# A change to a kernel

A Trainium2 kernel in raw Bass. Each change is traced through the code before it is run; then its result is given, and at the end why.

## The inputs

The reference program's inputs, by name, type and shape:

~~~text
x: float32 [32, 32, 512]
ctx_1024: float32 [32, 257, 512]
mask_Bx1xS2_if1: int32 [32, 1, 257]
L0_xattn_Wq: float32 [512, 512]
L0_xattn_bq: float32 [512]
L0_xattn_Wk: float32 [512, 512]
L0_xattn_bk: float32 [512]
L0_xattn_Wv: float32 [512, 512]
L0_xattn_bv: float32 [512]
L0_xattn_Wo: float32 [512, 512]
L0_xattn_bo: float32 [512]
L0_attn_qkv_weights: float32 [512, 1536]
L0_ffn_q_w: float32 [512, 512]
L0_ffn_q_b: float32 [512]
L0_ffn_k_w: float32 [512, 256]
L0_ffn_k_b: float32 [256]
L0_ffn_v_w: float32 [512, 256]
L0_ffn_v_b: float32 [256]
L0_ffn_o_w: float32 [512, 512]
L0_ffn_o_b: float32 [512]
L0_ffn_router_w: float32 [512, 8]
L0_ffn_router_b: float32 [8]
L0_ffn_w1: float32 [8, 512, 1024]
L0_ffn_b1: float32 [8, 1024]
L0_ffn_w2: float32 [8, 1024, 512]
L0_ffn_b2: float32 [8, 512]
L1_attn_Wq: float32 [2, 128, 512]
L1_attn_Wk: float32 [128, 512]
L1_attn_Wv: float32 [128, 512]
L1_attn_Wo: float32 [512, 256]
L1_ffn_router_w: float32 [8, 512]
L1_ffn_w1: float32 [8, 512, 2048]
L1_ffn_w2: float32 [8, 2048, 512]
~~~

## The kernel

This version passes the check below. Parts that the changes do not touch are left out, as marked.

~~~python
from contextlib import ExitStack
import numpy as np
import concourse.bass as bass
from concourse import mybir
F32 = mybir.dt.float32
F32R = mybir.dt.float32r
I32 = mybir.dt.int32
U32 = mybir.dt.uint32
ALU = mybir.AluOpType
ACT = mybir.ActivationFunctionType
X = mybir.AxisListType.X
ds = bass.ds
P = 128
B, S, D = 32, 32, 512
# ... lines 15 to 18 left out
NB = P // S
SL = 4
H, DH = 16, 32
G = 4
LAT, KPH = 256, 16
E = 8
ST = 2 * B * S // P + E - 1
F0, F1 = 1024, 2048
HS = 128
# ... lines 28 to 32 left out
for _name, _n in (("ident", P), ("ones", P), ("before", P), ("eye_tile", T * 32),
                  ("causal", S), ("cos", HS), ("sin", HS), ("block_causal", P),
# ... lines 35 to 39 left out
def tables():
# ... lines 41 to 47 left out
    theta = np.float32(10000.0) ** (np.float32(-2.0) * np.arange(0, HS, 2, dtype=np.float32) / np.float32(HS))
# ... lines 49 to 75 left out
class Core:
    def __init__(self, nc, ctx, A):
        self.nc, self.A = nc, A
        self.sb = lambda name, shape, dt=F32: ctx.enter_context(nc.sbuf_tensor(name, shape, dt))
        self.x = self.sb("x", [P, T, D])
        self.rows = self.sb("rows", [P, T, D])
# ... lines 82 to 88 left out
        dram = lambda name, rows: nc.dram_tensor(name, [rows, D], F32, kind="Internal").ap()
        self.rows_out = dram("rows_out", (T + 1) * P)
        self.sums = [dram(f"sums{n}", (T + 1) * P) for n in range(2)]
        self.v_last = nc.dram_tensor("v_last", [B, D], F32, kind="Internal").ap()
# ... lines 93 to 95 left out
def phase_cross0(nc, core):
# ... lines 97 to 100 left out
    with ExitStack() as ctx:
        sb = lambda name, shape, dt=F32: ctx.enter_context(nc.sbuf_tensor("c0_" + name, shape, dt))
        sem = semaphores(nc, ctx, "c0_")
        pb = lambda name, banks: ctx.enter_context(nc.psum_tensor("c0_" + name, [P, banks, 512], F32))
        wq, wo = sb("wq", [P, K, D]), sb("wo", [P, K, D])
        wk, wv = core.rows[:, 0:K, :], core.rows[:, K:2 * K, :]
        wkh, wkl, wvh, wvl = (sb(n, [P, K, D], F32R) for n in ("wkh", "wkl", "wvh", "wvl"))
        zero = sb("zero", [P, D])
        bq, bk = sb("bq", [P, G]), sb("bk", [P, G])
        bv, bo = sb("bv", [P, D]), sb("bo", [P, D])
# ... lines 111 to 118 left out
        xn = sb("xn", [P, D])
# ... lines 120 to 122 left out
        v = sb("v", [P, 2, 2, D])
        vlast = sb("vlast", [B, D])
# ... lines 125 to 129 left out
        o = sb("o", [P, D])
        oT = sb("oT", [P, K, P])
        KV = pb("KV", 3)
        SC = pb("SC", 2)
# ... lines 134 to 170 left out
        def _(sp):
# ... lines 172 to 204 left out
            for spare in (core.rows_out, *core.sums):
# ... lines 206 to 256 left out
        def _(dve):
# ... lines 258 to 296 left out
            dve.tensor_tensor(klast[:].rearrange("p b g -> p g b"), SC[:, 0, 0:G * B].rearrange("p (g b) -> p g b", g=G),
# ... lines 298 to 307 left out
            def tile(j, first=False, last=False):
# ... lines 309 to 313 left out
                for b in range(NB):
                    i, s = NB * j + b, b % 2
                    more = not (last and b == NB - 1)
                    for hf in range(2):
                        heads = slice(2 * hf, 2 * hf + 2)
                        dve.drain()
                        dve.wait_ge(scores_ready, 2 * i + hf + 1)
                        dve.scalar_tensor_tensor(sm[:, s, heads, :], SC[:, :, 0:SK], float(DH) ** -0.5,
# ... lines 322 to 324 left out
                        dve.tensor_reduce(nmax[:, s, heads], sm[:, s, heads, :], X, ALU.max, negate=True)\
# ... lines 326 to 360 left out
        def _(act):
# ... lines 362 to 365 left out
            def copy_t(out, u, bank):
                act.wait_ge(t_ready, u)
                act.activation(out, TB[:, bank, 0:out.free_size()], ACT.Copy).then_inc(t_free[bank], 1)
            def high_ctx(r, loads, slot, e):
                act.wait_ge(ctx_in[r], 16 * loads)
                act.activation(ctxh[:, slot, :, e, :], raw[:, r], ACT.Copy).then_inc(ctx_high, 1)
            act.wait_ge(wk_in, 16)
            act.activation(wkh[:], wk, ACT.Copy).then_inc(w_high, 1)
# ... lines 374 to 376 left out
            act.activation(wvh[:], wv, ACT.Copy).then_inc(w_high, 1)
# ... lines 378 to 410 left out
        def _(pe):
            def free(bank, v):
# ... lines 413 to 418 left out
            def make_q(v):
                free(0, v)
# ... lines 421 to 435 left out
            def scores(i, b, hf):
                pe.wait_ge(masked, 2 * i + hf + 1)
                pe.sem_inc(scores_begun, 1)
                for g in range(G):
                    for r in range(2 * hf, 2 * hf + 2):
                        rows = slice(S * r, S * r + S)
                        op = pe.matmul(SC[S * g:S * g + S, r % 2, 0:SK], qT[rows, g, b, :], kT[rows, b // 2, b % 2, g, :],
# ... lines 443 to 458 left out
            for g in range(G):
                for k in range(K):
                    op = pe.matmul(SC[:, 0, B * g:B * g + B], wk[:, k, P * g:P * g + P], lastT[:, k, :],
# ... lines 462 to 467 left out
            def turn(j, n):
                free(n % 2, USES // 2 * j + n // 2)
# ... lines 470 to 475 left out
            def output(j, n):
                turn(j, n)
                free(0, USES // 2 * j + (n - 1) // 2 + 1)
# ... lines 479 to 486 left out
            def tile(j, first=False, last=False):
                for b in range(NB):
                    i, s = NB * j + b, b % 2
                    slot = (b // 2 + 1) % 2
                    keys, values = not (last and b >= 2), not (last and b == NB - 1)
# ... lines 492 to 516 left out
                    if values:
# ... lines 518 to 526 left out
                    if values:
# ... lines 528 to 547 left out
def phase_self0(nc, core):
    A, x, tab = core.A, core.x, core.tab
    with ExitStack() as ctx:
# ... lines 551 to 554 left out
        CHUNKS = ("Q", "K", "V", "LQK", "LV", "OUT")
        DEEP = {c: K for c in CHUNKS} | {"OUT": 2}
        WIDE = {c: D for c in CHUNKS} | {"LV": LAT}
        raw = {c: sb("raw" + c, [P, DEEP[c], WIDE[c]]) for c in CHUNKS}
        high = {c: sb("high" + c, [P, DEEP[c], WIDE[c]], F32R) for c in CHUNKS}
        low = {c: sb("low" + c, [P, DEEP[c], WIDE[c]], F32R) for c in CHUNKS}
        latb, latob = sb("latb", [P, LC]), sb("latob", [P, D])
# ... lines 562 to 564 left out
        xn = [sb(f"xn{n}", [P, D]) for n in range(2)]
        xh, xl = ([sb(f"{a}{n}", [P, K, P], F32R) for n in range(2)] for a in ("xh", "xl"))
        qT, kn, vn = sb("qT", [P, H, 32]), sb("kn", [P, D]), sb("vn", [P, D])
# ... lines 568 to 575 left out
        SC = [ctx.enter_context(nc.psum_tensor(f"s0_SC{n}", [P, 512], F32)) for n in range(2)]
        PV = ctx.enter_context(nc.psum_tensor("s0_PV", [P, 512], F32))
        PIECES = {c: K if c in "QKV" else 1 for c in CHUNKS}
        chunk_in = {c: [sem(f"in{c}{i}") for i in range(PIECES[c])] for c in CHUNKS}
        chunk_high, chunk_low = {c: sem("high" + c) for c in CHUNKS}, {c: sem("low" + c) for c in CHUNKS}
        biases_in, mhalf_set, rows_stored = sem("biases_in"), sem("mhalf_set"), sem("rows_stored")
        var_ready, rstd_ready, xn_ready, xh_ready = ([sem(f"{a}{n}") for n in range(2)] for a in ("var_ready", "rstd_ready", "xn_ready", "xh_ready"))
        made, free = ([sem(f"{a}{n}") for n in range(5)] for a in ("made", "free"))
# ... lines 584 to 590 left out
        BANK = {"Q": 0, "K": 1, "V": 2, "XT1": 3, "LQK": 4, "LV": 0, "AOT": 1, "XT0": 2, "OUT": 3, "LG": 1, "ROWST": 4}
        ORDER = (("Q", 0), ("K", 0), ("V", 0), ("XT1", 1), ("LQK", 1), ("AOT", 2), ("XT0", -1), ("LV", 1), ("OUT", 2), ("LG", 4), ("ROWST", 3))
        LAST_ORDERS = {T + 1: (("LG", 4), ("ROWST", 3), ("AOT", 2), ("LG", 3), ("OUT", 2)), T + 2: (("ROWST", 3), ("LG", 3))}
        PERIODS = range(-1, T + 1)
        place, counts = {}, [0] * 5
        for j in range(-1, T + 3):
            for name, lag in LAST_ORDERS.get(j, ORDER):
                if 0 <= j - lag < T:
                    counts[BANK[name]] += 1
                    place[name, j - lag] = (BANK[name], counts[BANK[name]])
        def bank(name, t):
            return R[:, place[name, t][0], :]
        def wait_made(eng, name, t):
            eng.wait_ge(made[place[name, t][0]], place[name, t][1])
        def wait_read(eng, name, t):
            eng.wait_ge(free[place[name, t][0]], place[name, t][1])
        def piece(a, c, i):
            return a[c][:, i:i + 1, :] if PIECES[c] > 1 else a[c][:]
        def is_tile(t):
            return 0 <= t < T
        block = ctx.enter_context(nc.Block())
        @block.sync
        def _(sp):
            for c in ("Q", "K", "V"):
                n = "QKV".index(c)
                for k in range(K):
                    sp.dma_start(raw[c][:, k, :], A["wqkv"][P * k:P * k + P, D * n:D * n + D]).then_inc(chunk_in[c][k], 16)
# ... lines 618 to 629 left out
        def _(pool):
# ... lines 631 to 636 left out
            def low_chunk(c):
                pool.wait_ge(chunk_high[c], 1)
                pool.tensor_tensor(piece(low, c, 0), piece(raw, c, 0), piece(high, c, 0).bitcast(F32), ALU.subtract).then_inc(chunk_low[c], 1)
# ... lines 640 to 650 left out
        def _(dve):
            by_head = lambda a: a.rearrange("p (h k) -> p h k", h=H)
            flat = lambda a: a.rearrange("p h k -> p (h k)")
# ... lines 654 to 667 left out
            def low_x(n, t):
                dve.wait_ge(xh_ready[n], t + 1)
                dve.tensor_tensor(xl[n][:].rearrange("p k n -> p (k n)"), bank(f"XT{n}", t),
                                  xh[n][:].rearrange("p k n -> p (k n)").bitcast(F32), ALU.subtract)\
                   .then_inc(free[place[f"XT{n}", t][0]], 1)
            def low_chunk(c, first=0, last=K):
                for i in range(first, last):
                    dve.wait_ge(chunk_high[c], i + 1)
                    dve.tensor_tensor(piece(low, c, i), piece(raw, c, i), piece(high, c, i).bitcast(F32), ALU.subtract)\
                       .then_inc(chunk_low[c], 1)
            def add_heads(t):
                dve.wait_ge(pv_made[0], t + 1)
                dve.drain()
                dve.tensor_tensor(hm[:], by_head(PV[:]), ri[0][:].unsqueeze(2).to_broadcast([P, H, DH]), ALU.mult).then_inc(heads_read, 1)
                dve.drain()
                dve.tensor_tensor(x[:, t, :], x[:, t, :], flat(hm[:]), ALU.add)
                variance(1, t)
            def query_T(t):
                wait_made(dve, "Q", t)
                dve.transpose(flat(qT[:]), bank("Q", t)).then_inc(free[place["Q", t][0]], 1)
            def latent_heads(t):
                dve.wait_ge(pv_made[1], t + 1)
                dve.drain()
                dve.tensor_tensor(ao[:].rearrange("p (h k) -> p h k", h=H), PV[:, 0:LAT].rearrange("p (h k) -> p h k", h=H),
                                  ri[1][:].unsqueeze(2).to_broadcast([P, H, KPH]), ALU.mult).then_inc(ao_ready, 1)
            def latent_query_key(t):
# ... lines 694 to 699 left out
                dve.tensor_tensor(lkn[:], bank("LQK", t)[:, LAT:2 * LAT], latb[:, LAT:2 * LAT], ALU.add)\
                   .then_inc(free[place["LQK", t][0]], 1)
                dve.drain()
                dve.transpose(flat(lqT[:]), flat(qpad[:]))
                dve.transpose(lkT[:], lkn[:]).then_inc(lqT_ready, 1)
            def latent_value(t):
                wait_made(dve, "LV", t)
                dve.tensor_tensor(lvn[:], bank("LV", t)[:, 0:LAT], latb[:, 2 * LAT:LC], ALU.add).then_inc(free[place["LV", t][0]], 1)
            def shift0(t):
                dve.wait_ge(sc_made[0], t + 1)
                dve.scalar_tensor_tensor(sm[0][:], by_head(SC[0][:]), float(DH) ** -0.5,
# ... lines 711 to 715 left out
            def shift1(t):
                dve.wait_ge(sc_made[1], t + 1)
                dve.tensor_reduce(nm[1][:], by_head(SC[1][:]), X, ALU.max, negate=True)
                dve.drain()
                dve.tensor_tensor(sm[1][:], by_head(SC[1][:]), nm[1][:].unsqueeze(2).to_broadcast([P, H, S]), ALU.add)\
                   .then_inc(shifted[1], 1)
            def exps(n, t):
                dve.wait_ge(exp_done[n], t + 1)
                dve.transpose(flat(pT[n][:]), flat(sm[n][:])).then_inc(pT_ready[n], 1)
# ... lines 725 to 727 left out
            def low_ao(t):
                dve.wait_ge(aoh_ready, t + 1)
                dve.tensor_tensor(aol[:].rearrange("p k n -> p (k n)"), bank("AOT", t)[:, 0:LAT],
                                  aoh[:].rearrange("p k n -> p (k n)").bitcast(F32), ALU.subtract).then_inc(free[place["AOT", t][0]], 1)
            def output(t):
                wait_made(dve, "OUT", t)
                dve.tensor_tensor(core.rows[:, t, :], bank("OUT", t), latob[:], ALU.add).then_inc(free[place["OUT", t][0]], 1)
            def logits(t):
                wait_made(dve, "LG", t)
                dve.tensor_tensor(lg[:, t, :], bank("LG", t)[:, 0:E], rb[:], ALU.add).then_inc(free[place["LG", t][0]], 1)
            for j in PERIODS:
# ... lines 739 to 777 left out
                if is_tile(j - 4):
                    logits(j - 4)
                if is_tile(j - 1):
                    exps(1, j - 1)
            logits(T - 3)
            latent_heads(T - 1)
            low_ao(T - 1)
            logits(T - 2)
            output(T - 1)
            logits(T - 1)
# ... lines 788 to 799 left out
        def _(act):
            def high_chunk(c, first=0, last=None):
                for i in range(first, last or PIECES[c]):
                    act.wait_ge(chunk_in[c][i], 16)
                    act.activation(piece(high, c, i), piece(raw, c, i), ACT.Copy).then_inc(chunk_high[c], 1)
            def copy(name, t, out):
                wait_made(act, name, t)
                act.activation(out, bank(name, t), ACT.Copy).then_inc(free[place[name, t][0]], 1)
            def high_x(n, t):
                wait_made(act, f"XT{n}", t)
                act.activation(xh[n][:].rearrange("p k n -> p (k n)"), bank(f"XT{n}", t), ACT.Copy).then_inc(xh_ready[n], 1)
            def high_ao(t):
                wait_made(act, "AOT", t)
                act.activation(aoh[:].rearrange("p k n -> p (k n)"), bank("AOT", t)[:, 0:LAT], ACT.Copy).then_inc(aoh_ready, 1)
# ... lines 814 to 816 left out
            def rows_T(t):
                wait_made(act, "ROWST", t)
                act.activation(rowsT[:].rearrange("p k n -> p (k n)"), bank("ROWST", t), ACT.Copy).then_inc(free[place["ROWST", t][0]], 1)
            for j in PERIODS:
                if is_tile(j):
                    if j == 0:
                        high_chunk("V")
                    copy("K", j, kn[:])
                    copy("V", j, vn[:])
# ... lines 826 to 843 left out
                if is_tile(j - 3):
                    rows_T(j - 3)
            rows_T(T - 2)
            high_ao(T - 1)
            rows_T(T - 1)
# ... lines 849 to 851 left out
        def _(pe):
            def open_bank(name, t):
                b, n = place[name, t]
                if n > 1:
                    pe.wait_ge(free[b], n - 1)
            def transposes(name, t, src, count):
# ... lines 858 to 860 left out
                op.then_inc(made[place[name, t][0]], 1)
            def project(name, t, i, x_high, x_low, low_ready):
# ... lines 863 to 869 left out
                if i < 2 * deep:
                    op = pe.matmul(out, x_high[:, i // 2, :], (low, high)[i % 2][name][:, i // 2, :], start=(i == 0), stop=False)
                else:
                    op = pe.matmul(out, x_low[:, i - 2 * deep, :], high[name][:, i - 2 * deep, :], start=False, stop=(i == 3 * deep - 1))
                if i == 3 * deep - 1:
                    op.then_inc(made[place[name, t][0]], 1)
            def self_project(name, t, i):
                if name == "Q" and i == 0:
                    pe.wait_ge(xh_ready[0], t + 1)
                project(name, t, i, xh[0], xl[0], lambda: wait_read(pe, "XT0", t))
            def latent_project(name, t, i):
                if name == "LQK" and i == 0:
                    pe.wait_ge(xh_ready[1], t + 1)
                project(name, t, i, xh[1], xl[1], lambda: wait_read(pe, "XT1", t))
# ... lines 884 to 887 left out
            def heads(out, w, h, lhs, rhs, done):
                for b in range(NB):
                    rows = slice(S * b, S * b + S)
                    op = pe.matmul(out[rows, w * h:w * h + w], lhs[rows, h, :], rhs(rows), start=(h == 0), stop=(h == H - 1),
                                   skip_group_check=True)
                if h == H - 1:
                    op.then_inc(done, 1)
            def scores(t, h):
# ... lines 896 to 900 left out
                heads(SC[0], 32, h, qT, lambda rows: kn[rows, 32 * h:32 * h + 32], sc_made[0])
            def sums(t, h):
                if h == 0:
                    wait_read(pe, "V", t)
                    pe.wait_ge(pT_ready[0], t + 1)
                    if t > 1:
                        pe.wait_ge(ao_ready, t - 1)
                heads(PV, 32, h, pT[0], lambda rows: vn[rows, 32 * h:32 * h + 32], pv_made[0])
            def latent_scores(t, h):
# ... lines 910 to 913 left out
                heads(SC[1], 32, h, lqT, lambda rows: lkT[rows, 32 * (h // 2):32 * (h // 2) + 32], sc_made[1])
            def latent_sums(t, h):
# ... lines 916 to 919 left out
                heads(PV, KPH, h, pT[1], lambda rows: lvn[rows, KPH * h:KPH * h + KPH], pv_made[1])
            def logits(t):
                open_bank("LG", t)
                wait_read(pe, "ROWST", t)
                for k in range(K):
                    op = pe.matmul(bank("LG", t)[:, 0:E], rowsT[:, k, :], rw[:, k, :], start=(k == 0), stop=(k == K - 1))
                op.then_inc(made[place["LG", t][0]], 1)
            def rows_T(t):
                wait_read(pe, "OUT", t)
                transposes("ROWST", t, core.rows[:, t, :], K)
# ... lines 930 to 932 left out
            def x_T(n, t):
                pe.wait_ge(xn_ready[n], t + 1)
                transposes(f"XT{n}", t, xn[n], K)
            for j in PERIODS:
# ... lines 937 to 939 left out
                if is_tile(j - 1):
                    for h in range(H):
                        sums(j - 1, h)
# ... lines 943 to 951 left out
                if is_tile(j - 1):
                    x_T(1, j - 1)
# ... lines 954 to 961 left out
                if is_tile(j + 1):
                    x_T(0, j + 1)
# ... lines 964 to 972 left out
                if is_tile(j - 4):
                    if j == 4:
                        pe.wait_ge(biases_in, BIASES)
                    logits(j - 4)
                if is_tile(j - 3):
                    rows_T(j - 3)
            logits(T - 3)
            rows_T(T - 2)
# ... lines 981 to 983 left out
            logits(T - 2)
            for i in range(6):
                out_project(T - 1, i)
            rows_T(T - 1)
            logits(T - 1)
def phase_mixture(nc, core, n, F, biased, eps, scale, inputs=None, out=None):
# ... lines 990 to 997 left out
    with ExitStack() as ctx:
# ... lines 999 to 1014 left out
        if biased:
            b1 = sb("b1", [P, E, NF])
            b2, b2r = sb("b2", [3 * 32, D]), sb("b2r", [3 * 32, D], F32R)
# ... lines 1018 to 1020 left out
        w2h, w2l = sb("w2h", [P, NF, D], F32R), sb("w2l", [P, NF, D], F32R)
# ... lines 1022 to 1027 left out
        values = hl if n else sb("values", [P, 2 * T, 3 * ST + 1], F32R)
        lane_hot = (hh[:, 0:T, :], hh[:, T:2 * T, :]) if n else (hh[:, 0:T, :], hl[:, 0:T, :])
        tile_hot = core.rows[:, 7, 0:2 * T * ST].rearrange("p (i m) -> p i m", m=ST)
        row_told, gate_told = values[:, 0:2 * T, 0:ST + 1], values[:, 0:2 * T, ST + 1:3 * ST + 1]
        token_hot = w1l[:, 0, 0:T * P].rearrange("p (t n) -> p t n", n=P)
        yh, yl = w1h[:, 0, 0:D], w1h[:, 1, 0:D]
# ... lines 1034 to 1087 left out
        def _(sp):
# ... lines 1089 to 1093 left out
            def loads(e, first):
                for q in range(PIECES):
# ... lines 1096 to 1103 left out
                    if first and q == RING - 1:
                        sp.dma_start(core.sums[n][0:T * P, :].rearrange("(t p) d -> p t d", p=P), x[:]).then_inc(sums_set, 16)
# ... lines 1106 to 1112 left out
            for t in range(T):
                sp.dma_start(x[:, t, :], core.sums[n][P * t:P * t + P, :]).then_inc(x_in[t], 16)
# ... lines 1115 to 1120 left out
        def _(dve):
# ... lines 1122 to 1216 left out
            def splits(e, first):
                if not first:
                    before = dve.value_load(core.tiles_before[0:1, ds(e, 1)], min_val=0, max_val=ST)
                for q in range(PIECES):
                    is_w1, c, k = piece(q)
                    if is_w1:
                        high, low = (w[:, k:k + 2, 512 * c:512 * c + 512] for w in (w1h, w1l))
                    else:
                        high, low = (w[:, 4 * c + k:4 * c + k + 2, :] for w in (w2h, w2l))
# ... lines 1226 to 1230 left out
                    else:
                        dve.tensor_copy(high, stage[:, q % RING])
                        dve.drain()
                    dve.tensor_tensor(low, stage[:, q % RING], high.bitcast(F32), ALU.subtract).then_inc(split, 1)
# ... lines 1235 to 1262 left out
        def _(pool):
# ... lines 1264 to 1273 left out
            def scatter(m):
# ... lines 1275 to 1279 left out
                pool.indirect_dma_start(core.sums[n], bass.IndirectOffsetOnAxis(ap=core.row_of[:, m:m + 1], axis=0),
# ... lines 1281 to 1308 left out
        def _(act):
            def high_x(m):
                act.wait_ge(xT_made, m + 1)
                act.activation(xh[:].rearrange("p k n -> p (k n)"), XP[:, 0, :], ACT.Copy).then_inc(xh_made, 1)
            def copy_x(m):
                act.wait_ge(xT_made, m + 1)
                act.activation(xf, XP[:, 0, :], ACT.Copy).then_inc(xf_made, 1)
            def ahead(m, c, e):
# ... lines 1317 to 1319 left out
                act.activation(h[c % 2], HP[:, c % 2, :], ACT.Copy).then_inc(h_copied, 1)
                if opens_next(m, c):
                    high_x(m + 1)
            def middle(m, c, e):
# ... lines 1324 to 1333 left out
                act.activation(hh[:, 4 * c:4 * c + 4, :].rearrange("p k n -> p (k n)"), g[c % 2], ACT.Copy).then_inc(hh_made, 1)
            def end(m, c, e):
                if c == NC - 1 and isinstance(m, int) and m == ST - 1:
                    act.wait_ge(token_hot_made, 1)
                    act.wait_ge(y_part, NC * m + 2 * NC)
                    act.activation(yh, YP[:, 0, :], ACT.Copy, scale=core.gate_of[:, m:m + 1]).then_inc(yh_made, 1)
                elif c == NC - 1:
# ... lines 1341 to 1344 left out
                    act.activation(y, YP[:, 0, :], ACT.Copy, scale=core.gate_of[:, ds(m, 1)]).then_inc(y_copied, 1)
            act.sem_inc(y_copied, 1)
            for q in range(RING):
                is_w1, c, k = piece(q)
                act.wait_ge(piece_in[q], 16)
                act.activation(w1h[:, k:k + 2, 512 * c:512 * c + 512], stage[:, q], ACT.Copy).then_inc(first_high, 1)
            if biased:
                for c in range(2):
                    act.wait_ge(mixT_made, c + 1)
                    act.activation(mixT[:, 4 * c:4 * c + 4, :].rearrange("p t n -> p (t n)"), TP[0:96, c, :], ACT.Copy)\
# ... lines 1355 to 1361 left out
        def _(pe):
            flat = lambda a: a.rearrange("p t e -> p (t e)")
            pe.wait_ge(picked, 1)
            pe.matmul(RP[:, 0, 0:TE + E], tab("before"), flat(scan[0][:, 4:4 + T + 1, :]), start=True, stop=False)
            pe.wait_ge(scanned, 1)
            pe.matmul(RP[:, 0, 0:TE + E], tab("ones"), flat(scan[3][:, 3:3 + T + 1, :]), start=False, stop=True).then_inc(counted, 1)
# ... lines 1368 to 1381 left out
            def rows_T(m):
                pe.wait_ge(rows_in, 16 * m + 16)
                for k in range(K):
                    op = pe.transpose(XP[:, 0, P * k:P * k + P], xg[:, P * k:P * k + P], tab("ident"))
                op.then_inc(xT_made, 1)
            def ahead(m, c, e):
                if opens_next(m, c):
                    rows_T(m + 1)
# ... lines 1390 to 1427 left out
            rows_T(0)
# ... lines 1429 to 1442 left out
class ContextInputs:
    def __init__(self, nc, ctx, A):
# ... lines 1445 to 1447 left out
        self.wqkvh, self.wqkvl = sb("wqkvh", [P, K, 4 * HS], F32R), sb("wqkvl", [P, K, 4 * HS], F32R)
        self.wo, self.rw = sb("wo", [P, 2, D]), sb("rw", [P, K, E])
        self.ctxl = sb("ctxl", [3 * B, D])
        self.ctxT = sb("ctxT", [P, 2, NB, K, SKP])
        self.stage = sb("stage", [P, NB, 2, D])
# ... lines 1453 to 1462 left out
    def load(self, sp):
# ... lines 1464 to 1467 left out
        for i in range(3):
            sp.dma_start(self.ctxl[B * i:B * i + B, :], self.A["ctx"].rearrange("b k d -> b (k d)")[:, (SK - 1) * D:SK * D])\
# ... lines 1470 to 1478 left out
    def split_weights(self, dve):
        high, low = (w[:].rearrange("p k n -> p (k n)") for w in (self.wqkvh, self.wqkvl))
        dve.wait_ge(self.raw_in, 16)
        dve.tensor_copy(high, self.raw)
        dve.drain()
        dve.tensor_tensor(low, self.raw, high.bitcast(F32), ALU.subtract).then_inc(self.weights_split, 1)
def phase_layer1(nc, core, inputs):
    A, x, tab = core.A, core.x, core.tab
    with ExitStack() as ctx:
        sb = lambda name, shape, dt=F32: ctx.enter_context(nc.sbuf_tensor("l1_" + name, shape, dt))
        sem = semaphores(nc, ctx, "l1_")
        W3 = 3 * HS
        FAR_T, FAR_N = 3, 3
        flat = lambda a: a.rearrange("p k n -> p (k n)")
# ... lines 1493 to 1495 left out
        ctxn = [inputs.stage] + [sb(f"ctxn{n}", [P, NB, 2, D]) for n in range(1, FAR_N)]
        mhalf = sb("mhalf", [P, 1])
        stats, mv, veps, rstd = ([sb(f"{a}{n}", [P, w]) for n in range(3)] for a, w in (("stats", 6), ("mv", 2), ("veps", 1), ("rstd", 1)))
        woh, wol = sb("woh", [P, 2, D], F32R), sb("wol", [P, 2, D], F32R)
        xn, xT0 = [sb(f"xn{n}", [P, D]) for n in range(2)], sb("xT0", [P, K, P])
# ... lines 1501 to 1503 left out
        lastT, ctxl3 = sb("lastT", [3 * B, P], F32R), sb("ctxl3", [3 * B, D], F32R)
        fm, fs, fi, ex = sb("fm", [P, 1]), sb("fs", [P, 1]), sb("fi", [P, 1]), sb("ex", [P, D])
        t1, t2, r = sb("t1", [P, W3]), sb("t2", [P, W3]), sb("r", [P, W3])
        v = [sb(f"v{n}", [P, HS]) for n in range(2)]
        rT, sm, pT = sb("rT", [P, 3, P]), sb("sm", [P, 2, P]), sb("pT", [P, 2, P])
        nm, rs, ri = sb("nm", [P, 2]), sb("rs", [P, 2]), sb("ri", [P, 2])
        o, rowsT = sb("o", [P, 2, HS]), sb("rowsT", [P, K, P])
        oh, ol = sb("oh", [P, 2, P], F32R), sb("ol", [P, 2, P], F32R)
        lg, lmax, lsum, linv = sb("lg", [P, T, E]), sb("lmax", [P, T]), sb("lsum", [P, T]), sb("linv", [P, T])
        R = ctx.enter_context(nc.psum_tensor("l1_R", [P, 8, 512], F32))
        weights_in = inputs.weights_in
        WEIGHTS = 16 * 5
        ctxT_in, ctxn_in = [sem(f"ctxT_in{t}") for t in range(T)], [inputs.ctxn0_in] + [sem(f"ctxn_in{t}") for t in range(1, T)]
        mhalf_set, rows_stored = sem("mhalf_set"), sem("rows_stored")
        var_ready, rstd_ready, xn_ready = ([sem(f"{a}{n}") for n in range(3)] for a in ("var_ready", "rstd_ready", "xn_ready"))
        made, free = ([sem(f"{a}{n}") for n in range(8)] for a in ("made", "free"))
        lsl_ready, fmax, fexp, r_made, shifted, exp_done = (
# ... lines 1521 to 1534 stand in the diff
                if 0 <= j - lag < (EARLY if name in ("ROWST", "LG") else T)]
        for name, t in uses + list(TAIL):
            b = (0 if t > EARLY and t % 2 == 0 else 5) if name in ("ROWST", "LG") else BANK[name]
            counts[b] += 1
            place[name, t] = (b, counts[b])
        def bank(name, t):
            return R[:, place[name, t][0], :]
        def wait_made(eng, name, t):
            eng.wait_ge(made[place[name, t][0]], place[name, t][1])
        def wait_read(eng, name, t):
            eng.wait_ge(free[place[name, t][0]], place[name, t][1])
        def is_tile(t):
            return 0 <= t < T
        block = ctx.enter_context(nc.Block())
        @block.sync
        def _(sp):
# ... lines 1551 to 1561 left out
            for t in range(T - FAR_T):
                wait_made(sp, "LS", t)
                load_ctxT(t + FAR_T)
                wait_made(sp, "LO", t)
# ... lines 1566 to 1595 left out
        def _(dve):
# ... lines 1597 to 1606 left out
            def norm0(t):
                variance(0, t)
                if t > 0:
                    wait_made(dve, "XT0", t - 1)
                normed(0, t, xn[0][:])
            def low_x(t):
                dve.wait_ge(xh_ready, t + 1)
                dve.tensor_tensor(flat(xl[:]), bank("XT1", t), flat(xh[:]).bitcast(F32), ALU.subtract).then_inc(free[place["XT1", t][0]], 1)
            def low_o(t):
                dve.wait_ge(oh_ready, t + 1)
                dve.tensor_tensor(flat(ol[:]), bank("OT", t)[:, 0:2 * P], flat(oh[:]).bitcast(F32), ALU.subtract)\
                   .then_inc(free[place["OT", t][0]], 1)
            def last_score(t):
                wait_read(dve, "LS", t)
# ... lines 1621 to 1629 left out
            def feature_max(t):
                wait_made(dve, "LO", t)
                dve.tensor_reduce(fm[:], bank("LO", t), X, ALU.max, negate=True).then_inc(fmax, 1)
            def feature_softmax(t):
                dve.wait_ge(fexp, t + 1)
                dve.reciprocal(fi[:], fs[:])
                dve.drain()
                dve.scalar_tensor_tensor(x[:, t, :], ex[:], fi[:, 0:1], x[:, t, :], ALU.mult, ALU.add)
                variance(1, t)
            def rotate(t):
                wait_made(dve, "QKV", t)
                q = bank("QKV", t)[:, 0:W3]
                pair = lambda a: a.rearrange("p (h i c) -> p h i c", h=3, c=2)
                wide = lambda name: tab(name).rearrange("p (i c) -> p i c", c=2).unsqueeze(1)
                dve.tensor_tensor(t1[:].rearrange("p (h i) -> p h i", h=3), q.rearrange("p (h i) -> p h i", h=3),
                                  tab("cos").unsqueeze(1).to_broadcast([P, 3, HS]), ALU.mult)
                for c in range(2):
                    dve.tensor_tensor(pair(t2[:])[:, :, :, c], pair(q)[:, :, :, 1 - c],
# ... lines 1648 to 1654 stand in the diff
                                         tab("block_causal").unsqueeze(1).to_broadcast([P, 2, P]), ALU.mult, ALU.add)\
                   .then_inc(free[place["SC", t][0]], 1)
                dve.drain()
                dve.tensor_reduce(nm[:], sm[:], X, ALU.max, negate=True).then_inc(shifted, 1)
            def heads(t):
                dve.wait_ge(exp_done, t + 1)
                dve.reciprocal(ri[:], rs[:])
                wait_made(dve, "PV", t)
                dve.drain()
                dve.tensor_tensor(o[:], bank("PV", t)[:, 0:2 * HS].rearrange("p (h c) -> p h c", h=2),
                                  ri[:].unsqueeze(2).to_broadcast([P, 2, HS]), ALU.mult).then_inc(free[place["PV", t][0]], 1)
            def add_output(t):
                wait_made(dve, "WO", t)
                dve.tensor_tensor(x[:, t, :], x[:, t, :], bank("WO", t), ALU.add).then_inc(free[place["WO", t][0]], 1)
            def logits(t):
                wait_made(dve, "LG", t)
                dve.tensor_copy(lg[:, t, :], bank("LG", t)[:, 0:E]).then_inc(free[place["LG", t][0]], 1)
            norm0(0)
            for j in PERIODS:
                if is_tile(j - 3):
                    add_output(j - 3)
                if is_tile(j):
# ... lines 1677 to 1695 stand in the diff
                    logits(j - 3)
                if is_tile(j - 1):
                    softmax(j - 1)
                if is_tile(j):
# ... lines 1700 to 1723 stand in the diff
            dve.tensor_reduce(lmax[:], lg[:], X, ALU.max, negate=True)
            dve.drain()
            dve.tensor_tensor(lg[:], lg[:], wide8(lmax), ALU.add).then_inc(lshift, 1)
            dve.wait_ge(lexp, 1)
            dve.tensor_reduce(lsum[:], lg[:], X, ALU.add)
            dve.drain()
            dve.reciprocal(linv[:], lsum[:])
            dve.drain()
            dve.tensor_tensor(core.probs[:], lg[:], wide8(linv), ALU.mult)
        @block.scalar
        def _(act):
            def copy(name, t, out, w):
                wait_made(act, name, t)
                act.activation(out, bank(name, t)[:, 0:w], ACT.Copy).then_inc(free[place[name, t][0]], 1)
            def high(name, t, out, w, ready):
                wait_made(act, name, t)
                act.activation(out, bank(name, t)[:, 0:w], ACT.Copy).then_inc(ready, 1)
            def scores(t):
                wait_made(act, "LS", t)
                act.activation(ls[:], bank("LS", t)[:, 0:SK], ACT.Copy, scale=float(D) ** -0.5).then_inc(free[place["LS", t][0]], 1)
            def scores_T(t):
                wait_made(act, "LT", t)
                act.activation(lastT[:], bank("LT", t)[0:3 * B, 2 * P:3 * P], ACT.Copy)
                act.activation(flat(lT[:]), bank("LT", t)[:, 0:2 * P], ACT.Copy).then_inc(free[place["LT", t][0]], 1)
            def feature_exp(t):
                act.wait_ge(fmax, t + 1)
                act.activation(ex[:], bank("LO", t), ACT.Exp, bias=fm[:, 0:1], accum_out=fs[:, 0:1]).then_inc(free[place["LO", t][0]], 1)
                act.drain()
                act.sem_inc(fexp, 1)
            def exps(t):
                act.wait_ge(shifted, t + 1)
                for hd in range(2):
                    act.activation(sm[:, hd, :], sm[:, hd, :], ACT.Exp, bias=nm[:, hd:hd + 1], accum_out=rs[:, hd:hd + 1])
                act.drain()
# ... lines 1758 to 1772 stand in the diff
                    act.wait_ge(weights_in, WEIGHTS)
                    act.activation(ctxl3[:], ctxl[:], ACT.Copy).then_inc(w_high, 1)
                    act.activation(flat(woh[:]), flat(wo[:]), ACT.Copy).then_inc(w_high, 1)
                if 0 <= j - 3 < EARLY:
# ... lines 1777 to 1798 stand in the diff
        @block.tensor
        def _(pe):
            def open_bank(name, t):
                b, n = place[name, t]
                if n > 1:
                    pe.wait_ge(free[b], n - 1)
            def done(name, t, op):
                op.then_inc(made[place[name, t][0]], 1)
            def transposes(name, t, src, count):
                open_bank(name, t)
                for k in range(count):
                    op = pe.transpose(bank(name, t)[:, P * k:P * k + P], src[:, P * k:P * k + P], tab("ident"))
                done(name, t, op)
# ... lines 1812 to 1825 left out
            def x_T(n, t):
                pe.wait_ge(xn_ready[n], t + 1)
                transposes(f"XT{n}", t, xn[n], K)
            def scores(t):
                open_bank("LS", t)
                wait_read(pe, "XT0", t)
# ... lines 1832 to 1836 left out
                for k in range(K):
                    for b in range(NB):
                        rows = slice(S * b, S * b + S)
                        op = pe.matmul(bank("LS", t)[rows, 0:SK], xT0[:, k, rows], ctxT[t % FAR_T][:, b, k, 0:SK],
                                       start=(k == 0), stop=(k == K - 1))
                done("LS", t, op)
            def scores_T(t):
                open_bank("LT", t)
                wait_read(pe, "LS", t)
                for k in range(2):
                    pe.transpose(bank("LT", t)[:, P * k:P * k + P], ls[:, P * k:P * k + P], tab("ident"))
                pe.wait_ge(lsl_ready, t + 1)
                done("LT", t, pe.transpose(bank("LT", t)[0:3 * B, 2 * P:3 * P], lsl[:], tab("ident")))
            def linear(t):
                open_bank("LO", t)
                wait_read(pe, "LT", t)
                if t == 0:
                    pe.wait_ge(last_split, 1)
                pe.matmul(bank("LO", t), lastT[:], ctxl3[:], start=True, stop=True, skip_group_check=True)
                pe.wait_ge(ctxn_in[t], 16 * NB)
                for k in range(2):
                    for b in range(NB):
                        rows = slice(S * b, S * b + S)
                        op = pe.matmul(bank("LO", t)[rows, :], lT[:, k, rows], ctxn[t % FAR_N][:, b, k, :], start=False, stop=(k == 1),
                                       skip_group_check=True)
                done("LO", t, op)
            def qkv(t):
# ... lines 1864 to 1866 left out
                split_product("QKV", t, (xh, xl), (wqkvh, wqkvl), K, "XT1")
            def rotated_T(t):
                pe.wait_ge(r_made, t + 1)
                transposes("RT", t, r, 3)
            def head_scores(t):
                open_bank("SC", t)
                wait_read(pe, "RT", t)
                for hd in range(2):
                    op = pe.matmul(bank("SC", t)[:, P * hd:P * hd + P], rT[:, hd, :], rT[:, 2, :], start=True, stop=True)
                done("SC", t, op)
            def exps_T(t):
                pe.wait_ge(exp_done, t + 1)
                transposes("PTT", t, flat(sm[:]), 2)
            def sums(t):
                open_bank("PV", t)
                wait_read(pe, "PTT", t)
                wait_read(pe, "QKV", t)
                for hd in range(2):
                    op = pe.matmul(bank("PV", t)[:, HS * hd:HS * hd + HS], pT[:, hd, :], v[t % 2][:], start=True, stop=True)
                done("PV", t, op)
            def heads_T(t):
                wait_read(pe, "PV", t)
                transposes("OT", t, flat(o[:]), 2)
            def out(t):
                pe.wait_ge(oh_ready, t + 1)
                if t == 0:
                    pe.wait_ge(w_low, 1)
                split_product("WO", t, (oh, ol), (woh, wol), 2, "OT")
            def rows_T(t):
                pe.wait_ge(xn_ready[2], t + 1)
                transposes("ROWST", t, core.rows[:, t, :], K)
            def logits(t):
                wait_read(pe, "ROWST", t)
                product("LG", t, [rowsT[:, k, :] for k in range(K)], [rw[:, k, :] for k in range(K)], E)
# ... lines 1901 to 1952 stand in the diff
    with ExitStack() as ctx:
        core = Core(nc, ctx, A)
        phase_cross0(nc, core)
        if stop >= 1:
            phase_self0(nc, core)
        if stop >= 2:
            with ExitStack() as early:
                inputs = ContextInputs(nc, early, A)
                phase_mixture(nc, core, 0, F0, True, 1e-8, 0.3, inputs=inputs)
                if stop >= 3:
                    phase_layer1(nc, core, inputs)
        if stop >= 5:
# ... lines 1965 to 1975 left out
def layout(**inputs):
# ... lines 1977 to 1980 left out
    ctxT = np.zeros((B, D, SKP), ctx.dtype)
    ctxT[:, :, :SK] = ctx.transpose(0, 2, 1)
    heads = lambda w: w.reshape(w.shape[:-1] + (H, DH))[..., :KPH].reshape(w.shape[:-1] + (LAT,))
    d = {
        "tables": tables(),
        "x": c(a["x"].reshape(B * S, D)),
# ... lines 1987 to 1994 left out
        "lat_w": c(np.concatenate([heads(a["L0_ffn_q_w"]), a["L0_ffn_k_w"], a["L0_ffn_v_w"]], axis=1)),
        "lat_b": c(np.concatenate([heads(a["L0_ffn_q_b"]), a["L0_ffn_k_b"], a["L0_ffn_v_b"]])),
# ... lines 1997 to 1999 left out
        "wqkv1": c(np.concatenate([a["L1_attn_Wq"].reshape(2 * HS, D), a["L1_attn_Wk"], a["L1_attn_Wv"]], axis=0).T),
# ... lines 2001 to 2005 left out
def kernel(**inputs):
# ... lines 2007 to 2011 left out
    out = nc.dram_tensor("out", (B, S, D), F32, kind="ExternalOutput").ap()
# ... lines 2013 to 2015 left out
~~~

## The check

Each version is built for the chip and then run in the instruction-level simulator with its race detector on. The run must end, and the outputs must be finite and agree with the reference within bounds. A version can fail by a data race, a semaphore race, a deadlock, NaN or inf, wrong values, a read of memory that it has not written, or a refusal by the build. The simulator fills memory that was never written with NaN and refuses most reads of bytes that still belong to an earlier tile.

## Change 1, to the kernel above

~~~diff
--- before.py
+++ after.py
@@ -1521,14 +1521,14 @@
             sem(a) for a in ("lsl_ready", "fmax", "fexp", "r_made", "shifted", "exp_done"))
         lshift, lexp = sem("lshift"), sem("lexp")
         w_high, w_low, xh_ready, oh_ready, last_split = (sem(a) for a in ("w_high", "w_low", "xh_ready", "oh_ready", "last_split"))
-        BANK = {"LS": 0, "XT1": 1, "PTT": 2, "LT": 3, "XT0": 4, "QKV": 6, "PV": 2, "LO": 7, "OT": 1,
-                "RT": 3, "SC": 4, "WO": 6}
-        ORDER = (("LS", 0), ("XT1", 1), ("PTT", 2), ("XT0", -1), ("LT", 0), ("QKV", 1), ("ROWST", 3), ("PV", 2), ("LO", 0),
-                 ("OT", 2), ("RT", 1), ("LG", 3), ("WO", 2), ("SC", 1))
+        BANK = {"LS": 0, "XT0": 7, "XT1": 1, "PTT": 2, "LT": 3, "PV": 2, "QKV": 6, "OT": 1, "LO": 7,
+                "RT": 3, "WO": 6, "SC": 4}
+        ORDER = (("LS", 0), ("XT0", -1), ("XT1", 1), ("PTT", 2), ("LT", 0), ("PV", 2), ("QKV", 1), ("ROWST", 3), ("OT", 2),
+                 ("LO", 0), ("RT", 1), ("WO", 2), ("LG", 3), ("SC", 1))
         EARLY = 3
-        TAIL = (("XT1", 7), ("PTT", 6), ("ROWST", 3), ("QKV", 7), ("PV", 6), ("LG", 3), ("RT", 7), ("OT", 6), ("ROWST", 4),
-                ("SC", 7), ("WO", 6), ("LG", 4), ("PTT", 7), ("ROWST", 5), ("PV", 7), ("LG", 5), ("OT", 7), ("WO", 7),
-                ("ROWST", 6), ("LG", 6), ("ROWST", 7), ("LG", 7))
+        TAIL = (("XT1", 7), ("PTT", 6), ("ROWST", 3), ("PV", 6), ("QKV", 7), ("OT", 6), ("LG", 3), ("RT", 7), ("WO", 6),
+                ("ROWST", 4), ("SC", 7), ("LG", 4), ("ROWST", 5), ("PTT", 7), ("LG", 5), ("PV", 7), ("ROWST", 6), ("OT", 7),
+                ("LG", 6), ("WO", 7), ("ROWST", 7), ("LG", 7))
         PERIODS = range(-1, T)
         place, counts = {}, [0] * 8
         uses = [(name, j - lag) for j in PERIODS for name, lag in ORDER
@@ -1648,7 +1648,6 @@
                                       wide("sin")[:, :, :, c].to_broadcast([P, 3, HS // 2]), ALU.mult)
                 dve.drain()
                 dve.tensor_tensor(r[:], t1[:], t2[:], ALU.add).then_inc(r_made, 1)
-                dve.tensor_copy(v[t % 2][:], bank("QKV", t)[:, W3:W3 + HS]).then_inc(free[place["QKV", t][0]], 1)
             def softmax(t):
                 wait_made(dve, "SC", t)
                 dve.scalar_tensor_tensor(sm[:], bank("SC", t)[:, 0:2 * P].rearrange("p (h k) -> p h k", h=2), float(HS) ** -0.5,
@@ -1677,19 +1676,19 @@
                     last_score(j)
                 if is_tile(j - 1):
                     low_x(j - 1)
+                if is_tile(j - 2):
+                    heads(j - 2)
                 if is_tile(j - 3):
                     variance(2, j - 3)
                     normed(2, j - 3, core.rows[:, j - 3, :])
+                if is_tile(j - 1):
+                    rotate(j - 1)
+                if is_tile(j - 2):
+                    low_o(j - 2)
+                if is_tile(j):
+                    feature_max(j)
                 if is_tile(j + 2):
                     norm0(j + 2)
-                if is_tile(j - 1):
-                    rotate(j - 1)
-                if is_tile(j - 2):
-                    heads(j - 2)
-                if is_tile(j):
-                    feature_max(j)
-                if is_tile(j - 2):
-                    low_o(j - 2)
                 if is_tile(j):
                     feature_softmax(j)
                 if 0 <= j - 3 < EARLY:
@@ -1700,24 +1699,24 @@
                     normed(1, j, xn[1][:])
             add_output(5)
             low_x(7)
+            heads(6)
             variance(2, 5)
             normed(2, 5, core.rows[:, 5, :])
             rotate(7)
-            heads(6)
+            low_o(6)
             logits(3)
-            low_o(6)
             softmax(7)
             add_output(6)
+            logits(4)
             variance(2, 6)
             normed(2, 6, core.rows[:, 6, :])
-            logits(4)
+            logits(5)
             heads(7)
-            logits(5)
             low_o(7)
+            logits(6)
             add_output(7)
             variance(2, 7)
             normed(2, 7, core.rows[:, 7, :])
-            logits(6)
             logits(7)
             wide8 = lambda a: a[:].unsqueeze(2).to_broadcast([P, T, E])
             dve.drain()
@@ -1758,15 +1757,18 @@
                 act.sem_inc(exp_done, 1)
             def rows_T(t):
                 copy("ROWST", t, flat(rowsT[:]), D)
+            def values(t):
+                act.wait_ge(r_made, t + 1)
+                act.activation(v[t % 2][:], bank("QKV", t)[:, W3:W3 + HS], ACT.Copy).then_inc(free[place["QKV", t][0]], 1)
             for j in PERIODS:
                 if is_tile(j):
                     scores(j)
+                if is_tile(j + 1):
+                    copy("XT0", j + 1, flat(xT0[:]), D)
                 if is_tile(j - 1):
                     high("XT1", j - 1, flat(xh[:]), D, xh_ready)
                 if is_tile(j - 2):
                     copy("PTT", j - 2, flat(pT[:]), 2 * P)
-                if is_tile(j + 1):
-                    copy("XT0", j + 1, flat(xT0[:]), D)
                 if is_tile(j):
                     scores_T(j)
                 if j == -1:
@@ -1777,22 +1779,26 @@
                     rows_T(j - 3)
                 if is_tile(j - 2):
                     high("OT", j - 2, flat(oh[:]), 2 * P, oh_ready)
+                if is_tile(j - 1):
+                    values(j - 1)
+                if is_tile(j - 1):
+                    copy("RT", j - 1, flat(rT[:]), W3)
                 if is_tile(j):
                     feature_exp(j)
                 if is_tile(j - 1):
-                    copy("RT", j - 1, flat(rT[:]), W3)
                     exps(j - 1)
             high("XT1", 7, flat(xh[:]), D, xh_ready)
             copy("PTT", 6, flat(pT[:]), 2 * P)
             rows_T(3)
+            high("OT", 6, flat(oh[:]), 2 * P, oh_ready)
+            values(7)
             copy("RT", 7, flat(rT[:]), W3)
-            high("OT", 6, flat(oh[:]), 2 * P, oh_ready)
             rows_T(4)
             exps(7)
+            rows_T(5)
             copy("PTT", 7, flat(pT[:]), 2 * P)
-            rows_T(5)
+            rows_T(6)
             high("OT", 7, flat(oh[:]), 2 * P, oh_ready)
-            rows_T(6)
             rows_T(7)
             act.wait_ge(lshift, 1)
             act.activation(lg[:], lg[:], ACT.Exp).then_inc(lexp, 1)
@@ -1901,52 +1907,52 @@
             for j in PERIODS:
                 if is_tile(j):
                     scores(j)
+                if is_tile(j + 1):
+                    x_T(0, j + 1)
                 if is_tile(j - 1):
                     x_T(1, j - 1)
                 if is_tile(j - 2):
                     exps_T(j - 2)
-                if is_tile(j + 1):
-                    x_T(0, j + 1)
                 if is_tile(j):
                     scores_T(j)
+                if is_tile(j - 2):
+                    sums(j - 2)
                 if is_tile(j - 1):
                     qkv(j - 1)
                 if 0 <= j - 3 < EARLY:
                     rows_T(j - 3)
                 if is_tile(j - 2):
-                    sums(j - 2)
+                    heads_T(j - 2)
                 if is_tile(j):
                     linear(j)
+                if is_tile(j - 1):
+                    rotated_T(j - 1)
                 if is_tile(j - 2):
-                    heads_T(j - 2)
-                if is_tile(j - 1):
-                    rotated_T(j - 1)
+                    out(j - 2)
                 if 0 <= j - 3 < EARLY:
                     logits(j - 3)
-                if is_tile(j - 2):
-                    out(j - 2)
                 if is_tile(j - 1):
                     head_scores(j - 1)
             x_T(1, 7)
             exps_T(6)
             rows_T(3)
+            sums(6)
             qkv(7)
-            sums(6)
+            heads_T(6)
             logits(3)
             rotated_T(7)
-            heads_T(6)
+            out(6)
             rows_T(4)
             head_scores(7)
-            out(6)
             logits(4)
+            rows_T(5)
             exps_T(7)
-            rows_T(5)
+            logits(5)
             sums(7)
-            logits(5)
+            rows_T(6)
             heads_T(7)
+            logits(6)
             out(7)
-            rows_T(6)
-            logits(6)
             rows_T(7)
             logits(7)
 def build(nc, A, out, stop=5):
~~~

### Trace

1. The diff, hunk by hunk.
- BANK: XT0 moves from bank 4 to bank 7. ORDER and TAIL are permuted.
- `rotate`: the DVE copy to `v` is removed, together with its `free[6]` increment.
- DVE period: `heads(j-2)` moves before `variance(2, j-3)`, and `norm0(j+2)` moves after `feature_max(j)`. `rotate`, `low_o` and `feature_max` follow in that order.
- DVE tail: `heads(6)`, `low_o(6)` and several `logits` calls move.
- ACT: `values(t)` is new and writes `v[t % 2]` from bank 6. XT0's copy is earlier and RT's copy precedes `feature_exp`. The tail is permuted.
- PE: the period and tail are permuted to match.

2. Does every bank's `place` count follow PE issue order? Here T = 1024/128 = 8.
- Bank 7: j=-1 gives XT0(0)=1. j=0 gives XT0(1)=2, LO(0)=3. j=1 gives XT0(2)=4, LO(1)=5. j=6 gives XT0(7)=14, LO(6)=15. j=7 gives LO(7)=16. PE issues `x_T(0, j+1)` before `linear(j)`, which matches.
- Bank 6: QKV(j-1), WO(j-2), with tail QKV7, WO6, WO7. PE issues `qkv(7)`, `out(6)`, `out(7)`.
- Bank 1: XT1(j-1), OT(j-2), with tail XT1 7, OT6, OT7.
- Bank 2: PTT, PV of j-2, with tail PTT6, PV6, PTT7, PV7.
- Bank 3: LT(j), RT(j-1), with tail RT7. Bank 4 holds SC alone.
- Bank 5: ROWST/LG 0, 1, 2, then 3, 5, 7. Bank 0: the LS uses, then ROWST4, LG4, ROWST6, LG6. PE's tail issues rows and logits 3, 4, 5, 6, 7 alternately. All agree.

3. Can XT0 in bank 7 collide with LO's readers? DVE reads LO in `feature_max`. ACT reads it only after `act.wait_ge(fmax, t + 1)`, then increments `free[7]`. `x_T(0, j+1)` waits for that count through `open_bank`. `linear(j)` in turn waits for ACT's XT0(j+1) copy. Both kinds of `free[7]` increment come from ACT in the placed order, so no wait can be met by the wrong one. The waits on LO(t) take 2t+3 up to t=6 and 16 at t=7 (SP's only go up to t=4), following PE's own completions.

4. Is `xT0` overwritten while `scores(j)` reads it? ACT passes `wait_made(act, "LS", j)` in its own `scores(j)` before copying XT0(j+1), so those matmuls have completed. `scores(j+1)` waits with `wait_read(pe, "XT0", t)`. Similarly, `norm0(j+2)` waits for XT0(j+1) made before rewriting `xn[0]`.

5. The new `values(t)`: fp32 PSUM to fp32 SBUF on ScalarE is legal. DVE also reads bank 6, and the Trainium skill's PSUM page says that even two readers on the same bank and quadrant collide. `act.wait_ge(r_made, t + 1)` orders them: `r` follows `dve.drain()`, so both QKV reads have finished. The only QKV increment of `free[6]` is now ACT's, one per tile as before, and it also covers DVE's reads. WO(t-1) waits for it, and DVE increments for WO only after that matmul. Increments by the two engines are therefore strictly ordered.

6. Who still reads `v[t % 2]`? `sums(t-2)` does. ACT's `high("OT", t-2)` one period earlier waits for OT made; `heads_T(t-2)` waited for PV read, which followed `wait_made(dve, "PV", t-2)`. The matmuls have ended. The reader `sums(t)` waits for QKV read and hence for ACT's write.

7. First periods.
- j=-1: PE transposes x(0), ACT copies it, and DVE runs `norm0(1)`.
- j=0: `scores(0)`, `x_T(0,1)`, `scores_T(0)`, `linear(0)`. DVE runs `last_score(0)`, `feature_max(0)`, `norm0(2)`, then `feature_softmax(0)`.
- `norm0(2)` now stands behind LO(0), and `linear(0)` waits for `last_split`. Could a helper queue serve tile 2's rstd before producing `last_split`? The lines that increment `last_split` and `rstd_ready` are left out, so this point stays open. The printed DVE order of variances, 2 then 0 then 1 within each period, is unchanged.
- j=1: LO(1) is count 5, after XT0(2) count 4. `norm0(3)` waits for made[7] at 4, already reached.

8. A middle period, j=5.
- DVE `heads(3)` needs PV(3): exps_T(3), ACT PTT copy, `sums(3)`, none needing later DVE work. `normed(2, 2)` then opens PE `rows_T(2)`, issued after `sums(3)` and `qkv(4)`. `qkv(4)` needs `low_x(4)`, which precedes heads, and WO(2) read, from `add_output(2)`.
- ACT `rows_T(2)` and `high("OT", 3)` precede `values(4)`. `heads_T(3)` needs only heads and `low_x(4)`. `rotate(4)` needs QKV(4), then `low_o(3)` needs `oh_ready`.
- PE `linear(5)` needs LT read and XT0(6) read. `rotated_T(4)` needs r and LT(5) read. `out(3)` needs `low_o(3)` and `values(4)`, both upstream. `logits(2)` has its rows copied. `head_scores(4)` needs RT read; ACT does RT before `feature_exp(5)`.
- DVE then passes `feature_max(5)`, `norm0(7)`, softmax work, `logits(2)` and `softmax(4)`. No cycle appears.

9. Single buffers after the reorder. `o` in `heads(t)` is written after PV(t) made, which PE issues after `heads_T(t-1)`. `oh` is rewritten after OT(t) made, later on PE than `out(t-1)`; `ol` follows `oh_ready`. `r` is rewritten after QKV(t) made, later than `rotated_T(t-1)`. `rT` follows RT(t) made, later than `head_scores(t-1)`. `pT` is covered by OT's earlier wait. `sm` and `nm` in `softmax(j-1)` follow `heads(j-2)`, which waited for exps and PV. `fm` is rewritten after `feature_softmax(j-1)` waited for `fexp`.

10. Tail. `heads(6)` gets PV6; ACT then does OT6, `values(7)`, RT7, rows4. `rows_T(4)` waits for LS(7) read and normed tile 4, done at j=7. `out(6)` waits for `low_o(6)` and QKV7 read. `softmax(7)` releases exps7, and `exps_T(7)` comes after `rows_T(5)`, whose row was normalised before `rotate(7)` and whose bank was freed by `logits(3)`. ACT rows5 precedes PTT7, as in PE's order. `rows_T(6)` has row 6 and LG4 read before DVE reaches `logits(5)` and `heads(7)`. OT7, `logits(6)`, `out(7)`, `add_output(7)`, rows7 and logits7 then drain. `rowsT` copies each follow the previous PE `logits`.

11. Same-engine neighbours: `heads` keeps its drain between `ri` and its use, and `rotate` keeps its drain before `r`. `add_output(6)` and `variance(2, 6)` now have `logits(4)` between them instead of nothing. `lg` is still followed by `dve.drain()` before its reduction.

12. Forecast: a pass. The riskiest new access is ACT's read of bank 6 into `v`, closed by `act.wait_ge(r_made, t + 1)` and the drain before `r`. The residual risk is a deadlock from unseen helper-queue order around `last_split` with the later `norm0`.

Verdict before the run: it passes the check (chance of passing: 84 in 100).

### Result

The version passed the check. It also gave the right result on a Trainium2 chip.

## Why change 1 passed

A near version failed with a data race:

~~~text
PsumBankConflict: PSUM bank conflict (core 0): Activation READ(l1_R) and the earlier DVE READ(l1_R) both use PSUM bank 6, partitions 0-31, and nothing orders them: the earlier instruction is DVE instruction #1019 and engine Activation is only synchronized with DVE instructions through #1016.
Prior Instruction I-8544 : DVE TensorTensor out=[dt.float32@l1_t2_set+1:[[384, 128], [2, 192]]] in=[dt.float32@l1_R_set+3072:[[4096, 128], [2, 192]], dt.float32@table_set+801:[[1319, 128], [0, 3], [2, 64]]] op=AluOpType.mult 
[cut]
~~~

From that version to this one:

~~~diff
--- before.py
+++ after.py
@@ -1759,5 +1759,5 @@
                 copy("ROWST", t, flat(rowsT[:]), D)
             def values(t):
-                wait_made(act, "QKV", t)
+                act.wait_ge(r_made, t + 1)
                 act.activation(v[t % 2][:], bank("QKV", t)[:, W3:W3 + HS], ACT.Copy).then_inc(free[place["QKV", t][0]], 1)
             for j in PERIODS:
@@ -1776,6 +1776,4 @@
                     act.activation(ctxl3[:], ctxl[:], ACT.Copy).then_inc(w_high, 1)
                     act.activation(flat(woh[:]), flat(wo[:]), ACT.Copy).then_inc(w_high, 1)
-                if is_tile(j - 1):
-                    values(j - 1)
                 if 0 <= j - 3 < EARLY:
                     rows_T(j - 3)
@@ -1783,4 +1781,6 @@
                     high("OT", j - 2, flat(oh[:]), 2 * P, oh_ready)
                 if is_tile(j - 1):
+                    values(j - 1)
+                if is_tile(j - 1):
                     copy("RT", j - 1, flat(rT[:]), W3)
                 if is_tile(j):
@@ -1791,6 +1791,6 @@
             copy("PTT", 6, flat(pT[:]), 2 * P)
             rows_T(3)
+            high("OT", 6, flat(oh[:]), 2 * P, oh_ready)
             values(7)
-            high("OT", 6, flat(oh[:]), 2 * P, oh_ready)
             copy("RT", 7, flat(rT[:]), W3)
             rows_T(4)
~~~

The easiest place to break was bank 6 in `rotate` and `values`. `rotate(t)` reads `bank("QKV", t)` three times on DVE: once for `t1`, then twice in the loop over `c` for `t2`. The copy to `v` used to be a fourth DVE read, so DVE alone read QKV. Moving it to ACT makes a second engine read that bank. The deciding rule is on the Trainium skill's PSUM page: two engines on one bank and quadrant at once collide, reads against reads included.

Here `act.wait_ge(r_made, t + 1)` keeps them apart. `r_made` is incremented by the add that writes `r`, which stands behind `dve.drain()`, so all three reads have ended. ACT's increment of `free[6]` then covers DVE's reads as well.

The near version had `wait_made(act, "QKV", t)`, which orders ACT behind PE's matmuls, but not behind `rotate`'s reads. Its message names Activation READ against DVE instruction #1019 in bank 6, with Activation synchronized only through #1016. I-8544 writes `l1_t2_set+1` and reads `l1_R_set+3072`: it is the `c = 1` multiply of `rotate`, since 3072 is 6 × 512. The changed wait closes exactly this pair. The moves of `values` behind `high("OT", ...)` change where ACT stalls; that they are not needed against this conflict follows from the code, not run.

The trace in hindsight. Step 5 decided it: it found the two-engine read and the `r_made` wait that orders it. One slip there: "both QKV reads have finished". `rotate` makes three QKV reads, one for `t1` and two in the loop over `c`; the drain covers all three, so the conclusion holds. The bank 7 counts (LO at 2t+3, 16 at t=7) recount correctly. Step 7 left a doubt resting on unprinted lines, the increments of `last_split` and `rstd_ready`; the completed run shows no deadlock there.

To carry over. When a PSUM read moves to another engine, check that its wait follows the old engine's remaining reads of that bank, or that those reads wait for it, and not only that it follows the matmul that filled the bank.
